# A change to a kernel

A Trainium2 kernel in raw Bass for eight cores. Each change is traced through the code before it is run; then its result is given, and at the end why.

## The inputs

From the reference program:

~~~python
kernel_name = 'mk_seq_preln_d2_jaxref_r8_b1bc8b'
~~~

The reference program's inputs, by name, type and shape, before any split over the cores:

~~~text
L0_attn_x: float32 [8, 256, 128]
L0_attn_Wqkv: float32 [128, 384]
L0_attn_Wproj: float32 [128, 128]
L0_attn_cascade_w: float32 [15]
L0_ffn_w1_w: float32 [512, 128]
L0_ffn_w1_s: float32 [512]
L0_ffn_w2_w: float32 [512, 128]
L0_ffn_w2_s: float32 [512]
L0_ffn_h1_w: float32 [512, 512]
L0_ffn_h1_s: float32 [512]
L0_ffn_h2_w: float32 [512, 512]
L0_ffn_h2_s: float32 [512]
L0_ffn_w3_w: float32 [128, 512]
L0_ffn_w3_s: float32 [128]
L1_attn_W_q: float32 [128, 128]
L1_attn_W_k: float32 [128, 128]
L1_attn_W_v: float32 [128, 128]
L1_attn_W_o: float32 [128, 128]
L1_attn_R: float32 [8, 16]
L1_ffn_gate_w: float32 [128, 8]
L1_ffn_gate_b: float32 [8]
L1_ffn_w1: float32 [8, 128, 512]
L1_ffn_w3: float32 [8, 128, 512]
L1_ffn_w2: float32 [8, 512, 128]
~~~

## The kernel

This version passes the check below. Parts that the changes do not touch are left out, as marked.

~~~python
from contextlib import ExitStack
import numpy as np
import concourse.bass as bass
from concourse import mybir
ALU = mybir.AluOpType
ACT = mybir.ActivationFunctionType
F32 = mybir.dt.float32
BF16 = mybir.dt.bfloat16
I32 = mybir.dt.int32
AX = mybir.AxisListType
P = 128
NCORES, T, D = 8, 256, 128
TB = T // P
BANK = 512
H, HD = 16, 8
HID = 512
HT = HID // P
C, CP = 25, 32
# ... lines 19 to 23 left out
HG = 4
NG = H // HG
E = 8
EPS = 1e-5
SCALE = float(1.0 / np.sqrt(HD))
BIG = 1e30
Q_SLOTS = (0, 0, 0, 1, 1, 2)
# ... lines 31 to 36 stand in the diff
class Resident:
    pass
class NormSemaphores:
    pass
# ... lines 41 to 43 left out
class LayerNorm:
    def __init__(self, nc, r, turn, tp, idle):
        self.nc, self.r, self.turn, self.tp, self.idle = nc, r, turn, tp, idle
    def vector(self, dve):
        nc, r, turn, sems = self.nc, self.r, self.turn, self.r.norm_sems
        half_var, deviation, guess, product, root = (r.norm_small[:, i, :] for i in range(5))
        for tb in range(TB):
# ... lines 51 to 55 left out
        for tb in range(TB):
# ... lines 57 to 59 left out
        nc.vector.tensor_scalar(half_var, r.norm_moments[:, :, 1], EPS, -0.5, ALU.add, ALU.mult).then_inc(sems.var_ready, 1)
# ... lines 61 to 64 left out
        nc.vector.tensor_tensor(root, guess, half_var, ALU.mult).then_inc(sems.refined, 1)
        dve.wait_ge(sems.refined, 3 * turn + 1)
        nc.vector.tensor_tensor(product, root, guess, ALU.mult).then_inc(sems.refined, 1)
        dve.wait_ge(sems.refined, 3 * turn + 2)
        nc.vector.scalar_tensor_tensor(root, product, 1.5, guess, ALU.add, ALU.mult).then_inc(sems.refined, 1)
        dve.wait_ge(sems.refined, 3 * turn + 3)
        for tb in range(TB):
            nc.vector.tensor_scalar(r.xn[:, tb, :], r.x[:, tb, :], r.norm_moments[:, tb, 0:1], root[:, tb:tb + 1],
                                    ALU.subtract, ALU.mult).then_inc(sems.normed, 1)
        dve.wait_ge(sems.turned, TB * turn + 2)
        nc.vector.tensor_copy(r.xnT[:, P:T], self.tp[:, 1, 0:P])
    def tensor(self, pe):
# ... lines 77 to 79 left out
        for tb in range(TB):
            pe.wait_ge(sems.normed, TB * turn + tb + 1)
            nc.tensor.transpose(self.tp[:, tb, 0:P], r.xn[:, tb, :], r.ident[:]).then_inc(sems.turned, 1)
    def scalar(self, act):
        nc, r, turn, sems = self.nc, self.r, self.turn, self.r.norm_sems
        act.wait_ge(r.consts_ready, 1)
# ... lines 86 to 121 left out
def project_rotated(nc, r):
    with ExitStack() as ctx:
        def sem(name):
            return ctx.enter_context(nc.semaphore(f"p0_{name}"))
# ... lines 126 to 143 left out
        def _(dve):
            dve.wait_ge(r.rot_loaded, 16)
            for s in range(2):
                dve.wait_ge(projected, s + 1)
                nc.vector.tensor_tensor(straight[:, s, :], pp[:, 2 * s, 0:T], r.rot[:, s, 0, :], ALU.mult).then_inc(multiplied, 1)
                nc.vector.tensor_tensor(crossed[:, s, :], pp[:, 2 * s + 1, 0:T], r.rot[:, s, 1, :],
                                        ALU.mult).then_inc(multiplied, 1)
# ... lines 151 to 162 left out
def cascade_attention(nc, r, a):
    with ExitStack() as ctx:
        def sb(name, shape, dt=F32):
            return ctx.enter_context(nc.sbuf_tensor(f"ca_{name}", shape, dt))
        def sem(name):
            return ctx.enter_context(nc.semaphore(f"ca_{name}"))
# ... lines 169 to 174 left out
        probT = sb("probT", [P, 2, 3 * P])
# ... lines 176 to 182 left out
        ps = ctx.enter_context(nc.psum_tensor("ca_ps", [P, 2, BANK], F32))
        pb = ctx.enter_context(nc.psum_tensor("ca_pb", [P, BANK], F32))
        pt = ctx.enter_context(nc.psum_tensor("ca_pt", [P, 2, BANK], F32))
        po = ctx.enter_context(nc.psum_tensor("ca_po", [P, TB, H, HD], F32))
        pf = ctx.enter_context(nc.psum_tensor("ca_pf", [P, TB, BANK], F32))
        (scored, scores_copied, bias_ready, maxed, exped, inverted, mixed, turned, probT_copied, weighed,
         all_inverted, normed, attn_turned, attnT_copied, projected) = (sem(n) for n in (
             "scored scores_copied bias_ready maxed exped inverted mixed turned probT_copied weighed "
             "all_inverted normed attn_turned attnT_copied projected").split())
        block = ctx.enter_context(nc.Block())
        norm = LayerNorm(nc, r, 1, pt, pb[:])
        @block.sync
        def _(sp):
            load_rest(sp, r, a)
# ... lines 197 to 207 stand in the diff
                pe.wait_ge(r.masked, h + 1)
                if h >= 2:
                    pe.wait_ge(scores_copied, h - 1)
                for tb in range(TB):
                    mine = slice(AT[tb].stop - P, AT[tb].stop)
                    nc.tensor.matmul(ps[:, h % 2, AT[tb]], r.queries[:, h, tb * P:(tb + 1) * P], r.kT[:, 0:KEYS[tb]],
                                     start=True, stop=False, skip_group_check=True)
                    last = nc.tensor.matmul(ps[:, h % 2, mine], r.ident_b[:], r.causal[:], start=False, stop=True,
                                            skip_group_check=True)
                last.then_inc(scored, 1)
            def bias(h):
                for n, tb in enumerate(ORDER):
                    pe.wait_ge(mixed, TB * (h - 1) + n + 1)
                    last = nc.tensor.matmul(pb[:, 0:KEYS[tb]], mix[:, (h - 1) % 2, tb:tb + 1].broadcast_to((P, P)),
                                            prob[:, (h - 1) % 2, AT[tb]], start=(n == 0), stop=(n == TB - 1),
                                            skip_group_check=True)
                last.then_inc(bias_ready, 1)
            def turn(h):
                pe.wait_ge(exped, TB * (h + 1))
# ... lines 227 to 230 left out
                last.then_inc(turned, 1)
            def weigh(h):
                pe.wait_ge(probT_copied, h + 1)
                own = slice(h * HD, (h + 1) * HD)
                nc.tensor.matmul(po[:, 0, h, :], probT[:, h % 2, 0:P], r.v0[:, 0, own], start=True, stop=True,
                                 skip_group_check=True)
                nc.tensor.matmul(po[:, 1, h, :], probT[:, h % 2, P:2 * P], r.v0[:, 0, own], start=True, stop=False,
                                 skip_group_check=True)
                nc.tensor.matmul(po[:, 1, h, :], probT[:, h % 2, 2 * P:3 * P], r.v0[:, 1, own], start=False, stop=True,
                                 skip_group_check=True).then_inc(weighed, 1)
# ... lines 241 to 252 left out
            for tb in range(TB):
                pe.wait_ge(normed, tb + 1)
                nc.tensor.transpose(pt[:, tb, 0:P], attn[:, tb, :], r.ident[:]).then_inc(attn_turned, 1)
# ... lines 256 to 282 left out
        def _(dve):
            def peak(h):
# ... lines 285 to 328 left out
def feed_forward(nc, r):
    with ExitStack() as ctx:
        def sb(name, shape, dt=F32):
            return ctx.enter_context(nc.sbuf_tensor(f"ff_{name}", shape, dt))
        def sem(name):
            return ctx.enter_context(nc.semaphore(f"ff_{name}"))
# ... lines 335 to 340 left out
        up, gated, first, summed, gelued, out_ready, out_scaled = (
# ... lines 342 to 345 left out
        def _(pe):
            pe.wait_ge(r.ff_w_loaded, 16 * 10)
            for f in range(HT):
                own = slice(f * P, (f + 1) * P)
                nc.tensor.matmul(pu[:, f, 0:T], r.w1T[:, own], r.xnT[:], start=True, stop=True)
                nc.tensor.matmul(pu[:, f, T:2 * T], r.w2T[:, own], r.xnT[:], start=False, stop=True,
                                 skip_group_check=True).then_inc(up, 1)
# ... lines 353 to 401 left out
def project_hashed(nc, r):
    with ExitStack() as ctx:
        def sem(name):
            return ctx.enter_context(nc.semaphore(f"p1_{name}"))
# ... lines 406 to 436 left out
def clustered_attention(nc, r):
    with ExitStack() as ctx:
        def sb(name, shape, dt=F32):
            return ctx.enter_context(nc.sbuf_tensor(f"cl_{name}", shape, dt))
        def sem(name):
            return ctx.enter_context(nc.semaphore(f"cl_{name}"))
        def per_group(name):
            return [sem(f"{name}{g}") for g in range(NG)]
# ... lines 445 to 447 left out
        LAG = 2
        steps = [(n, n % NG) for n in range(rounds * NG)]
# ... lines 450 to 460 left out
        W = HG * CP
        ROUNDS = TOP // 8
        GP = HG * TB
        GIVEN = HG * (HD + 1)
        cent_own = sb("cent_own", [P, H * CP])
# ... lines 466 to 471 left out
        work = sb("work", [P, NG, T])
        best = sb("best", [P, NG, TOP])
        mass = sb("mass", [P, NG])
        base = sb("base", [P, NG, T])
        baseT = sb("baseT", [P, NG, T])
        labelT_f = sb("labelT_f", [P, NG, T])
# ... lines 478 to 485 stand in the diff
        factor = sb("factor", [P, TB, HG])
        picked = sb("picked", [P, TB, HG, HD])
        attn = sb("attn", [P, TB, D])
        attnT = sb("attnT", [P, TB, P])
        ps = ctx.enter_context(nc.psum_tensor("cl_ps", [P, 2, BANK], F32))
        pst = ctx.enter_context(nc.psum_tensor("cl_pst", [P, 2, BANK], F32))
        pm = ctx.enter_context(nc.psum_tensor("cl_pm", [P, NG, T], BF16))
        pw = ctx.enter_context(nc.psum_tensor("cl_pw", [P, TB, T], F32))
        po_bank = ctx.enter_context(nc.psum_tensor("cl_po", [P, BANK], F32))
        po = po_bank[:, 0:TB * HG * CP].rearrange("p (t j c) -> p t j c", t=TB, c=CP)
        pbase = ctx.enter_context(nc.psum_tensor("cl_pbase", [P, BANK], F32))
        bits_at = (pm[:, :, 0:P], pw[:].rearrange("p b t -> p (b t)").bitcast(BF16).rearrange("p (g t) -> p g t", g=NG)[:, :, 0:P])
        pn = po_bank[:]
        pl = (pw[:, 0, :], pst[:, 0, 0:T], pst[:, 1, 0:T], pw[:, 1, :])
        def group_labels(g, tb):
            return r.label[:, tb, g * HG:(g + 1) * HG, :].rearrange("p h c -> p (h c)")
        sizes_at, rest_at, given_at = (slice(T, T + NG), slice(T, T + HG * HD), slice(T + HG * HD, T + HG * HD + TB * GIVEN))
        (labelled, counted, sized, filled_ready, inverted, averaged, moved, far, copied, leasts, split_steps, stored, bits_turned,
         bits_copied, by_tokens, q1_ready, v_ready) = (sem(n) for n in (
             "labelled counted sized filled_ready inverted averaged moved far copied leasts split_steps stored bits_turned "
             "bits_copied by_tokens q1_ready v_ready").split())
        (tallied, summed, cl_sized, size_inverted, scale_ready, cent_ready, labels_turned, labelT_copied, logits_ready, peaked,
         logit_maxed, softmaxed, total_inverted, base_ready, base_turned, base_copied, valued, masked, gave, kept, own_labels,
         bars) = (sem(n) for n in (
# ... lines 510 to 518 stand in the diff
        block = ctx.enter_context(nc.Block())
        norm = LayerNorm(nc, r, 3, ps, po_bank[:])
        @block.tensor
        def _(pe):
            def count(n, g):
# ... lines 524 to 527 left out
                heads = slice(g * HG, (g + 1) * HG)
                for tb in range(TB):
                    nc.tensor.matmul(ps[:, n % 2, 0:WC], r.bits[:, tb, heads, :, :].rearrange("p j e i -> p (j e i)"),
                                     r.label[:, tb, heads, 0:C], start=(tb == 0), stop=(tb == TB - 1))
# ... lines 532 to 580 left out
            def logits(g):
                pe.wait_ge(cent_ready, g + 1)
                if g in (1, 2):
                    pe.wait_ge(copied, len(steps) - 2 + g)
# ... lines 585 to 587 left out
            def turn_base(g):
# ... lines 589 to 591 left out
                for t in range(TB):
                    last = nc.tensor.transpose(pbase[:, t * P:(t + 1) * P], base[:, g, t * P:(t + 1) * P], r.ident[:])
                last.then_inc(base_turned, 1)
            def value(g):
# ... lines 596 to 602 stand in the diff
                pe.wait_ge(mass_given[g], 1)
                for t in range(TB):
                    last = nc.tensor.matmul(pbase[:, given_at][:, t * GIVEN:(t + 1) * GIVEN], labelT_f[:, g, t * P:(t + 1) * P],
# ... lines 606 to 648 stand in the diff
                if g:
                    pe.wait_ge(picked_ready, g)
                for tb in range(TB):
# ... lines 652 to 658 stand in the diff
                count(n, g)
                if n == 0:
                    turn_bits()
                if n == LAG - 1:
                    project_by_tokens(0)
                if n == LAG:
                    pe.wait_ge(bits_copied, TB)
                if n >= LAG:
                    distance(*steps[n - LAG])
                if n == LAG + 1:
                    project_by_tokens(1)
            pe.wait_ge(v_ready, 1)
# ... lines 671 to 684 left out
            for g in range(1, NG):
                tally(g)
            for g in range(1, NG):
                turn_labels(g)
# ... lines 689 to 695 stand in the diff
                score(h)
            keep_warm(nc, r, po_bank[:], 5)
            pe.wait_ge(labelT_copied, 2)
            turn_parts(0)
            keep_warm(nc, r, po_bank[:], 2)
            pe.wait_ge(softmaxed, NG)
            for g in range(NG):
                first, more = g * HG, g + 1 < NG
                if g:
                    weigh(first - 1)
                scoreT(first)
# ... lines 707 to 731 left out
            for tb in range(TB):
                pe.wait_ge(out_ready, NG)
                nc.tensor.transpose(ps[:, tb, 0:P], attn[:, tb, :], r.ident[:]).then_inc(featuresT, 1)
            for tb in range(TB):
                pe.wait_ge(features_copied, TB)
                nc.tensor.matmul(pst[:, tb, 0:D], attnT[:, tb, :], r.wo1[:], start=True, stop=True).then_inc(projected, 1)
            norm.tensor(pe)
        @block.scalar
        def _(act):
            def sizes(n, g):
                act.wait_ge(counted, n + 1)
                if n >= 2:
                    act.wait_ge(inverted, n - 1)
                    act.wait_ge(filled_ready, n - 1)
                nc.scalar.activation(size[:, n % 2, :], ps[:, n % 2, WC:WC + C], ACT.Copy, bias=EMPTY).then_inc(sized, 1)
            def copy_distance(n, g):
# ... lines 748 to 750 left out
                nc.scalar.activation(dist[:, g, :], pst[:, n % 2, 0:TB * WC], ACT.Copy).then_inc(copied, 1)
# ... lines 752 to 756 left out
            def finish(g):
                act.wait_ge(total_inverted, g + 1)
                act.wait_ge(topped[g], 1)
                nc.scalar.activation(base[:, g, :], work[:, g, :], ACT.Relu, scale=total[:, g, 1:2]).then_inc(base_ready, 1)
            def copy_labels(first, last):
                act.wait_ge(labels_turned, last)
                nc.scalar.activation(labelT_f[:, first:last, :], pm[:, first:last, :], ACT.Copy).then_inc(labelT_copied, 1)
            def copy_base(g):
                act.wait_ge(base_turned, g + 1)
                nc.scalar.activation(baseT[:, g, :], pbase[:, 0:T], ACT.Copy).then_inc(base_copied, 1)
            def keep(g):
                act.wait_ge(gave, g + 1)
                dst = r.base_out[:, :, g * HG:(g + 1) * HG, :].rearrange("p t j d -> p t (j d)")
# ... lines 770 to 776 stand in the diff
                    act.wait_ge(weighed, h - 1)
                nc.scalar.activation(probT[:, h % 2, :, :].rearrange("p b t -> p (b t)"), pst[:, h % 2, :], ACT.Exp, scale=SCALE).then_inc(exped, 1)
            def copy_out(g):
# ... lines 780 to 786 stand in the diff
                    act.wait_ge(bits_turned, n + 1)
                    nc.scalar.activation(r.bitsT[:, :, n * P:(n + 1) * P], bits_at[n], ACT.Copy, scale=-1.0,
                                         bias=1.0).then_inc(bits_copied, 1)
                if n == LAG:
                    act.wait_ge(by_tokens, 1)
# ... lines 792 to 798 stand in the diff
                    copy_distance(*steps[n - LAG])
            n, g = steps[-LAG]
            copy_distance(n, g)
            copy_labels(0, 1)
# ... lines 803 to 808 left out
            for g in range(NG):
                first = g * HG
# ... lines 811 to 823 left out
            nc.scalar.activation(attnT[:, 0, :], ps[:, 0, 0:P], ACT.Copy).then_inc(features_copied, 1)
            norm.scalar(act)
        @block.gpsimd
        def _(pool):
            def fill(n, g):
# ... lines 829 to 831 left out
                nc.gpsimd.tensor_tensor(filled[:, n % 2, :].rearrange("p (j c) -> p j c", c=C), wide(size[:, n % 2, :]),
                                        r.own_heads[:].rearrange("p (j c) -> p j c", c=C), ALU.mult).then_inc(filled_ready, 1)
            def split_part(s, i):
                src = (r.q1T, r.k1T, r.q1)[s][:]
                to = [parts[:, s, m, :] if s < 2 else r.qtok[:, m, :, :].rearrange("p t d -> p (t d)") for m in range(3)]
                if i:
                    pool.wait_ge(split_steps, 4 * s + i)
                elif s == 2:
                    pool.wait_ge(q1_ready, 1)
                if i % 2 == 0:
                    op = nc.gpsimd.tensor_copy(to[i // 2], (src, left[:, s, :])[i // 2])
                else:
# ... lines 844 to 870 stand in the diff
                dve.wait_ge(sized, n + 1)
                nc.vector.reciprocal(rsize[:, n % 2, :], size[:, n % 2, :]).then_inc(inverted, 1)
            def average(n, g):
                dve.wait_ge(inverted, n + 1)
                nc.vector.tensor_tensor(fresh[:, n % 2, :].rearrange("p (j c) -> p j c", c=C),
                                        ps[:, n % 2, 0:WC].rearrange("p (j c) -> p j c", c=C), wide(rsize[:, n % 2, :]),
                                        ALU.mult).then_inc(averaged, 1)
            def move(n, g):
                dve.wait_ge(averaged, n + 1)
                dve.wait_ge(filled_ready, n + 1)
# ... lines 881 to 887 left out
            def label(n, g):
                dve.wait_ge(leasts, n + 1)
                nc.vector.tensor_tensor(r.label[:, :, g * HG:(g + 1) * HG, 0:C],
                                        dist[:, g, :].rearrange("p (t j c) -> p t j c", t=TB, c=C),
                                        least[:, g, :].rearrange("p (t j) -> p t j", t=TB).unsqueeze(3).broadcast_to(
                                            (P, TB, HG, C)), ALU.is_equal).then_inc(labelled, 1)
            def centroids(g):
                dve.wait_ge(summed, 1 if g == 0 else NG)
                own = slice(g * W, (g + 1) * W)
                nc.vector.tensor_tensor(cent_own[:, own], pn[:, own], r.head_mask[:, own], ALU.mult).then_inc(cent_ready, 1)
# ... lines 898 to 901 left out
            def invert_sizes(first, last):
                dve.wait_ge(cl_sized, 1 if first == 0 else 2)
                nc.vector.reciprocal(cl_rsize[:, first:last], cl_size[:, first:last]).then_inc(size_inverted, 1)
            def scales(first, last):
                dve.wait_ge(size_inverted, 1 if first == 0 else 2)
                nc.vector.tensor_scalar(scale[:, first:last], cl_rsize[:, first:last], SCALE, None, ALU.mult).then_inc(scale_ready, 1)
# ... lines 908 to 910 left out
            def scale_top(g):
                dve.wait_ge(peaked, g + 1)
                dve.wait_ge(scale_ready, 1 if g == 0 else 2)
                nc.vector.tensor_tensor(top_logit[:, g, 1:2], top_logit[:, g, 0:1], scale[:, g:g + 1],
                                        ALU.mult).then_inc(logit_maxed, 1)
# ... lines 916 to 918 left out
            def largest(g, i):
# ... lines 920 to 923 left out
                nc.vector.max(best[:, g, i * 8:(i + 1) * 8], (work if i else ex)[:, g, :]).then_inc(taken[g], 1)
            def take_out(g, i):
                dve.wait_ge(taken[g], 2 * i + 1)
                nc.vector.match_replace(work[:, g, :], best[:, g, i * 8:(i + 1) * 8], (work if i else ex)[:, g, :], -1.0).then_inc(
                    topped[g] if i == ROUNDS - 1 else taken[g], 1)
            def take(g, n):
                (largest, take_out)[n % 2](g, n // 2)
            def pick(g, between=(), first=0):
                between = list(between)
                for n in range(first, 2 * ROUNDS):
                    take(g, n)
                    if between:
# ... lines 936 to 943 stand in the diff
                dve.wait_ge(massed[g], 1)
                dve.wait_ge(total_inverted, g + 1)
                nc.vector.tensor_scalar(given[:, g, :, HD], r.pair_mask[:, :, HD], mass[:, g:g + 1], total[:, g, 1:2],
                                        ALU.mult, ALU.mult).then_inc(mass_given[g], 1)
            def mask(g):
                dve.wait_ge(valued, g + 1)
                nc.vector.tensor_tensor(given[:, g, :, 0:HD], pbase[:, rest_at].rearrange("p (j d) -> p j d", d=HD),
                                        r.pair_mask[:, :, 0:HD], ALU.mult).then_inc(masked, 1)
            def peaks(h):
                g, j = h // HG, h % HG
                dve.wait_ge(scored, h + 1)
# ... lines 955 to 968 stand in the diff
            def factors(g):
                dve.wait_ge(kept, g + 1)
                dve.wait_ge(den_inverted, g + 1)
                nc.vector.tensor_tensor(factor[:], rden[:], r.base_out[:, :, g * HG:(g + 1) * HG, HD], ALU.mult).then_inc(factored, 1)
            def exact_part(g):
                dve.wait_ge(factored, g + 1)
                nc.vector.tensor_tensor(picked[:], po[:, :, :, 0:HD], factor[:].unsqueeze(3).broadcast_to((P, TB, HG, HD)),
                                        ALU.mult).then_inc(picked_ready, 1)
            def add_rest(g):
                dve.wait_ge(picked_ready, g + 1)
                nc.vector.tensor_tensor(attn[:, :, g * HG * HD:(g + 1) * HG * HD].rearrange("p t (j d) -> p t j d", d=HD),
                                        picked[:], r.base_out[:, :, g * HG:(g + 1) * HG, 0:HD], ALU.add).then_inc(out_ready, 1)
# ... lines 981 to 997 left out
            label(*before_last)
# ... lines 999 to 1002 left out
            label(*last)
            pick(0, [lambda: invert_total(0), lambda: centroids(1), lambda: centroids(2), lambda: centroids(3),
                     lambda: count_tokens(1, NG), lambda: invert_sizes(1, NG), lambda: scales(1, NG)])
            top(1)
# ... lines 1007 to 1013 stand in the diff
                    peaks(g * HG + j)
                    for stage, other in beside[j] if g == 0 else ():
                        stage(other)
# ... lines 1017 to 1033 left out
            nc.vector.tensor_copy(attnT[:, 1, :], ps[:, 1, 0:P]).then_inc(features_copied, 1)
            for tb in range(TB):
                dve.wait_ge(projected, tb + 1)
                nc.vector.tensor_tensor(r.x[:, tb, :], r.x[:, tb, :], pst[:, tb, 0:D], ALU.add).then_inc(r.x_made, 1)
            norm.vector(dve)
def mixture(nc, r, out_dram):
    with ExitStack() as ctx:
        def sb(name, shape, dt=F32):
            return ctx.enter_context(nc.sbuf_tensor(f"me_{name}", shape, dt))
        def sem(name):
            return ctx.enter_context(nc.semaphore(f"me_{name}"))
        DEEP = 5
        LAG = 4
# ... lines 1047 to 1049 left out
        rest = sb("rest", [P, TB, 2 * E])
# ... lines 1051 to 1061 left out
        logits_ready, step, exped, up, gated, mult, used, added = (
# ... lines 1063 to 1067 left out
        def _(pe):
# ... lines 1069 to 1075 left out
            def down(u):
# ... lines 1077 to 1080 left out
                for tb in range(TB):
                    last = nc.tensor.matmul(po[:, e % 2, tb * D:(tb + 1) * D], hid[:, u % DEEP, tb * P:(tb + 1) * P],
                                            r.e_w2[:, e * HT + f, :], start=(f == tb == 0), stop=(f == HT - 1),
                                            skip_group_check=True)
# ... lines 1085 to 1107 left out
        def _(dve):
# ... lines 1109 to 1132 left out
            def softmax_logits():
                dve.wait_ge(exped, 1)
# ... lines 1135 to 1138 left out
                nc.vector.tensor_tensor(prob[:, :, 0:E], prob[:, :, 0:E], wide(rtotal), ALU.mult).then_inc(step, 1)
            def two_best():
# ... lines 1141 to 1146 left out
                for n in range(TB):
                    nc.vector.match_replace(rest[:, n, :], seek[:, n, :], prob[:, n, :], -2.0).then_inc(step, 1)
            def weights():
                dve.wait_ge(step, 13)
                nc.vector.tensor_tensor(picked[:], rest[:, :, 0:E], prob[:, :, 0:E], ALU.not_equal).then_inc(step, 1)
# ... lines 1152 to 1155 left out
                nc.vector.tensor_tensor(share[:], prob[:, :, 0:E], wide(rpair), ALU.mult).then_inc(step, 1)
                dve.wait_ge(step, 17)
                nc.vector.tensor_tensor(comb[:], share[:], picked[:], ALU.mult).then_inc(step, 1)
# ... lines 1159 to 1170 left out
            for e in range((len(units) - 1 - LAG) // HT, E):
                add_expert(e)
        @block.sync
        def _(sp):
            for tb in range(TB):
                sp.wait_ge(added, (E - 1) * TB + tb + 1)
                sp.dma_start(out_dram[tb * P:(tb + 1) * P, :], r.x[:, tb, :]).then_inc(r.out_stored, 16)
            sp.wait_ge(r.out_stored, 16 * TB)
# ... lines 1179 to 1186 stand in the diff
    sp.dma_start(r.ident[:], a["ident"]).then_inc(r.ident_loaded, 16)
    sp.dma_start(r.rot[:], a["rot"]).then_inc(r.rot_loaded, 16)
    sp.dma_start(r.cascade[:], a["L0_attn_cascade_w"].unsqueeze(0).broadcast_to((P, H - 1))).then_inc(r.cascade_loaded, 16)
    for dst, name in ((r.head_rows, "head_rows"), (r.ident_b, "ident_b"), (r.causal, "causal"), (r.wo0, "L0_attn_Wproj")):
        sp.dma_start(dst[:], a[name]).then_inc(r.attn_w_loaded, 16)
def load_rest(sp, r, a):
    for dst, name in ((r.w1T, "w1T"), (r.w2T, "w2T"), (r.s1, "w1_scale"), (r.s2, "w2_scale"), (r.sh1, "h1_scale"),
                      (r.sh2, "h2_scale")):
        sp.dma_start(dst[:], a[name]).then_inc(r.ff_w_loaded, 16)
    for dst, name in ((r.h1T, "h1T"), (r.h2T, "h2T"), (r.w3T, "w3T")):
        sp.dma_start(dst[:], a[name].rearrange("(k p) o -> p k o", p=P)).then_inc(r.ff_w_loaded, 16)
    sp.dma_start(r.s3[:], a["L0_ffn_w3_s"].unsqueeze(0).broadcast_to((P, D))).then_inc(r.ff_w_loaded, 16)
    for i, name in enumerate(("L1_attn_W_q", "L1_attn_W_k", "L1_attn_W_v")):
        sp.dma_start(r.wqkv1[:, i * D:(i + 1) * D], a[name]).then_inc(r.attn1_w_loaded, 16)
    sp.dma_start(r.wo1[:], a["L1_attn_W_o"]).then_inc(r.attn1_w_loaded, 16)
# ... lines 1202 to 1209 stand in the diff
    sp.dma_start(r.e_w2[:], a["L1_ffn_w2"].rearrange("e (k p) d -> p (e k) d", p=P)).then_inc(r.moe_w_loaded, 16)
    sp.dma_start(r.gate_w[:], a["L1_ffn_gate_w"]).then_inc(r.moe_w_loaded, 16)
    sp.dma_start(r.gate_b[:], a["L1_ffn_gate_b"].unsqueeze(0).broadcast_to((P, E))).then_inc(r.moe_w_loaded, 16)
def turn_rotary_weights(nc, pool, r):
    pool.wait_ge(r.wqkv0_loaded, 16)
    for odd in range(2):
        for s in range(2):
            src = r.wqkv0[:, s * D:(s + 1) * D].rearrange("p (h i e) -> p h i e", i=HD // 2, e=2)[:, :, :, odd]
            dst = r.wrot[:, odd, s, :].rearrange("p (h a i) -> p h a i", a=2, i=HD // 2)
            nc.gpsimd.tensor_copy(dst, src.unsqueeze(2).broadcast_to((P, H, 2, HD // 2))).then_inc(r.rotary_weights, 1)
def program(nc, a, out):
    with ExitStack() as ctx:
        def sb(name, shape, dt=F32):
            return ctx.enter_context(nc.sbuf_tensor(name, shape, dt))
        r = Resident()
        r.x, r.xn, r.xnT = sb("x", [P, TB, D]), sb("xn", [P, TB, D]), sb("xnT", [P, T])
        r.ident, r.ident_b, r.causal = sb("ident", [P, P]), sb("ident_b", [P, P], BF16), sb("causal", [P, P], BF16)
# ... lines 1227 to 1229 left out
        r.wqkv0, r.wo0, r.rot = sb("wqkv0", [P, 3 * D]), sb("wo0", [P, D]), sb("rot", [P, 2, 2, T])
        r.wrot, r.cascade = sb("wrot", [P, 2, 2, D]), sb("cascade", [P, H - 1])
        r.cascade_t = sb("cascade_t", [P, H - 1])
        r.head_rows = sb("head_rows", [P, H])
        r.qT, r.kT, r.v0 = sb("qT", [P, T]), sb("kT", [P, T]), sb("v0", [P, TB, D])
        r.queries = sb("queries", [P, H, T])
        r.w1T, r.w2T = sb("w1T", [P, HID]), sb("w2T", [P, HID])
        r.h1T, r.h2T = sb("h1T", [P, HT, HID]), sb("h2T", [P, HT, HID])
        r.w3T, r.s3 = sb("w3T", [P, HT, D]), sb("s3", [P, D])
        r.s1, r.s2, r.sh1, r.sh2 = (sb(n, [P, HT]) for n in ("s1", "s2", "sh1", "sh2"))
# ... lines 1240 to 1256 stand in the diff
        r.gate_w, r.gate_b = sb("gate_w", [P, E]), sb("gate_b", [P, E])
        def sem(name):
            return ctx.enter_context(nc.semaphore(name))
        r.x_loaded, r.ident_loaded, r.masks_loaded = sem("x_loaded"), sem("ident_loaded"), sem("masks_loaded")
        r.wqkv0_loaded, r.rot_loaded, r.cascade_loaded = sem("wqkv0_loaded"), sem("rot_loaded"), sem("cascade_loaded")
        r.attn_w_loaded, r.ff_w_loaded, r.attn1_w_loaded = sem("attn_w_loaded"), sem("ff_w_loaded"), sem("attn1_w_loaded")
        r.hash_loaded, r.moe_w_loaded = sem("hash_loaded"), sem("moe_w_loaded")
        r.out_stored, r.warm_ready = sem("out_stored"), sem("warm_ready")
        r.x_made, r.norm_sems = sem("x_made"), NormSemaphores()
        (r.norm_sems.stats_ready, r.norm_sems.aggregated, r.norm_sems.var_ready, r.norm_sems.rooted, r.norm_sems.guessed, r.norm_sems.refined,
         r.norm_sems.normed, r.norm_sems.turned) = (
# ... lines 1268 to 1273 stand in the diff
        feed_forward(nc, r)
        project_hashed(nc, r)
        clustered_attention(nc, r)
        mixture(nc, r, out)
def shape_constants():
    f, bf = np.float32, mybir.dt.np(BF16)
    k = {}
    k["ident"] = np.eye(P, dtype=f)
    k["ident_b"] = np.eye(P, dtype=bf)
    q, s = np.arange(P)[:, None], np.arange(P)[None, :]
    k["causal"] = np.where(s > q, -BIG, 0.0).astype(bf)
    inv = (f(1) / np.power(f(10000), np.arange(0, HD, 2, dtype=f) / f(HD))).astype(f)
    rot = np.zeros((P, 2, 2, T), f)
    for h in range(H):
        ang = np.outer(np.arange(T, dtype=f), inv * f(10000.0 ** (h / H))).T
        cos, sin = np.cos(ang), np.sin(ang)
        rows = slice(h * HD, (h + 1) * HD)
        rot[rows, 1, 0] = np.concatenate([cos, sin])
        rot[rows, 1, 1] = np.concatenate([-sin, cos])
    rot[:, 0] = rot[:, 1] * f(SCALE)
    k["rot"] = rot
    init = (np.arange(C) * (T - 1) / (C - 1)).astype(np.int64)
    pick = np.zeros((P, TB, H, CP), bf)
    for c, t in enumerate(init):
        pick[t % P, t // P, :, c] = 1
    k["first_labels"] = pick
    rows = np.zeros((4, HG * TB, C), f)
    rows[0], rows[1], rows[2], rows[3] = GRID / 4, ROUND, -ROUND, np.arange(C) * 2.0 ** -20
# ... lines 1302 to 1316 stand in the diff
    from concourse.bass_utils import run_bass_kernel_spmd
    given = {n: np.ascontiguousarray(v) for n, v in inputs.items()}
    for short in ("w1", "w2", "h1", "h2", "w3"):
        given[short + "T"] = np.ascontiguousarray(given[f"L0_ffn_{short}_w"].T)
    for short in ("w1", "w2", "h1", "h2"):
        given[short + "_scale"] = np.ascontiguousarray(given[f"L0_ffn_{short}_s"].reshape(HT, P).T)
# ... lines 1323 to 1334 left out
~~~

## The check

Each version is built for the chip and then run in the instruction-level simulator with its race detector on. The run must end, and the outputs must be finite and agree with the reference within bounds. A version can fail by a data race, a semaphore race, a deadlock, NaN or inf, wrong values, a read of memory that it has not written, or a refusal by the build. The simulator fills memory that was never written with NaN and refuses most reads of bytes that still belong to an earlier tile. The race detector takes semaphore waits and drains, with what follows from them, as order. Queue order serves between TensorE's matmuls and transposes, except in the row-tile case below; on another engine it does not order a compute instruction's write after an earlier compute instruction's read, whatever the distance. It also counts as data races, when nothing orders them, two engines on one PSUM bank and 32-partition quadrant, reads included; two matmuls from different row tiles of one tiling mode into one bank and quadrant; and two Pool instructions in which different Q7 cores both read or both write the same 16 partitions, the cores being counted from each operand's start partition. A wait on an engine's compute instruction covers its earlier compute instructions. Most reads of SBUF or PSUM bytes last written under another tensor's name are refused, padding included.

## Change 1, to the kernel above

~~~diff
--- before.py
+++ after.py
@@ -31,6 +31,8 @@
 K_SLOTS = (0, 1, 2, 0, 1, 0)
 SLOTS = len(Q_SLOTS)
 KROWS = HD * SLOTS
+QK_AT = (CP, 2 * CP, 0, 0)
+PARTS = 3
 BESIDE_PEAKS = (0, 1, 0, 0)
 EARLY = 2
 NORM_FILLERS = (11, 8, 13, 13)
@@ -197,11 +199,15 @@
         @block.gpsimd
         def _(pool):
             mask_queries(nc, pool, r, EARLY, H)
-            nc.gpsimd.memset(r.v32[:], 0.0).then_inc(r.consts_ready, 1)
-            pool.wait_ge(r.consts_ready, 3)
-            nc.gpsimd.memset(r.v32[:, :, :, HD:HD + 1], 1.0)
             nc.gpsimd.memset(r.spread[:], 0.0)
             nc.gpsimd.memset(r.ones_b[:], 1.0)
+            nc.gpsimd.memset(r.qs[:], 0.0).then_inc(r.stacks_cleared, 1)
+            nc.gpsimd.memset(r.ks[:], 1.0).then_inc(r.stacks_cleared, 1)
+            nc.gpsimd.memset(r.v128[:], 0.0).then_inc(r.stacks_cleared, 1)
+            pool.wait_ge(r.stacks_cleared, 3)
+            for h in range(H):
+                at = (h % HG) * CP + HD
+                nc.gpsimd.memset(r.v128[:, :, h, at:at + 1], 1.0)
         @block.tensor
         def _(pe):
             def score(h):
@@ -478,8 +484,6 @@
         given = sb("given", [P, NG, HG, HD + 1])
         peak = sb("peak", [P, NG, GP])
         rest = sb("rest", [P, NG, GP])
-        part = sb("part", [P, NG, P // GP, GP], BF16)
-        rows = sb("rows", [3 * GP, NG, P], BF16)
         probT = sb("probT", [P, 2, TB, T])
         outT = sb("outT", [P, 2, T])
         rden = sb("rden", [P, TB, HG])
@@ -510,9 +514,9 @@
              "tallied summed cl_sized size_inverted scale_ready cent_ready labels_turned labelT_copied logits_ready peaked "
              "logit_maxed softmaxed total_inverted base_ready base_turned base_copied valued masked gave kept own_labels "
              "bars").split())
-        (cleared, scored, maxed, peak_split, parts_ready, turned, rows_ready, scoredT, exped, weighed, outT_copied, out_turned,
+        (v_placed, scored, maxed, peak_split, parts_ready, turned, rows_ready, scoredT, exped, weighed, outT_copied, out_turned,
          den_inverted, factored, picked_ready, out_ready, featuresT, features_copied, projected) = (sem(n) for n in (
-             "cleared scored maxed peak_split parts_ready turned rows_ready scoredT exped weighed outT_copied out_turned "
+             "v_placed scored maxed peak_split parts_ready turned rows_ready scoredT exped weighed outT_copied out_turned "
              "den_inverted factored picked_ready out_ready featuresT features_copied projected").split())
         taken, topped, massed, mass_given = (per_group(n) for n in ("taken", "topped", "massed", "mass_given"))
         final = len(steps) - NG + 1
@@ -596,7 +600,7 @@
                 pe.wait_ge(base_copied, g + 1)
                 for t in range(TB):
                     last = nc.tensor.matmul(pbase[:, rest_at].rearrange("p (j d) -> p j d", d=HD), baseT[:, g, t * P:(t + 1) * P],
-                                            r.v32[:, t, g * HG:(g + 1) * HG, 0:HD], start=(t == 0), stop=(t == TB - 1))
+                                            r.v1[:, t, g * HG:(g + 1) * HG, :], start=(t == 0), stop=(t == TB - 1))
                 last.then_inc(valued, 1)
             def give(g):
                 pe.wait_ge(masked, g + 1)
@@ -606,43 +610,37 @@
                                             given[:, g, :, :].rearrange("p j d -> p (j d)"), start=True, stop=True)
                 last.then_inc(gave, 1)
             def score(h):
-                g = h // HG
                 pe.wait_ge(own_labels, h + 1)
-                pe.wait_ge(bars, g + 1)
+                pe.wait_ge(bars, h + 1)
                 if h >= 2:
                     pe.wait_ge(maxed, h - 1)
                 for tb in range(TB):
-                    own = slice(tb * P, (tb + 1) * P)
-                    nc.tensor.matmul(ps[:, h % 2, tb * T:(tb + 1) * T], r.qs[:, h, own], r.ks[:, h, :], start=True, stop=False)
-                    last = nc.tensor.matmul(ps[:, h % 2, tb * T:(tb + 1) * T], r.labelT[:, h, own], r.bar[:, g, :], start=False, stop=True)
+                    last = nc.tensor.matmul(ps[:, h % 2, tb * T:(tb + 1) * T], r.qs[:, h, tb * P:(tb + 1) * P], r.ks[:, h, :],
+                                            start=True, stop=True)
                 last.then_inc(scored, 1)
             def turn_parts(g):
                 pe.wait_ge(parts_ready, g + 1)
                 if g:
-                    pe.wait_ge(rows_ready, g)
-                nc.tensor.transpose(pm[:, 0, 0:P], part[:, g, :, :].rearrange("p a n -> p (a n)"), r.ident_b[:]).then_inc(turned, 1)
+                    pe.wait_ge(rows_ready, g * HG)
+                for tb in range(TB):
+                    last = nc.tensor.transpose(pm[:, 0, tb * P:(tb + 1) * P], group_labels(g, tb), r.ident_b[:])
+                last.then_inc(turned, 1)
             def scoreT(h):
-                g, j = h // HG, h % HG
-                pe.wait_ge(rows_ready, g + 1)
+                pe.wait_ge(rows_ready, h + 1)
                 if h >= 2:
                     pe.wait_ge(exped, h - 1)
                 for kb in range(TB):
-                    d = pst[:, h % 2, kb * T:(kb + 1) * T]
-                    own = slice(kb * P, (kb + 1) * P)
-                    nc.tensor.matmul(d, r.ks[:, h, own], r.qs[:, h, :], start=True, stop=False, skip_group_check=True)
-                    nc.tensor.matmul(d, r.bar[:, g, own], r.labelT[:, h, :], start=False, stop=False, skip_group_check=True)
-                    for tb in range(TB):
-                        last = nc.tensor.matmul(d[:, tb * P:(tb + 1) * P], r.row_pick[:, j * TB + tb, :], rows[:, g, :],
-                                                start=False, stop=(tb == TB - 1), skip_group_check=True)
+                    last = nc.tensor.matmul(pst[:, h % 2, kb * T:(kb + 1) * T], r.ks[:, h, kb * P:(kb + 1) * P], r.qs[:, h, :],
+                                            start=True, stop=True)
                 last.then_inc(scoredT, 1)
             def weigh(h):
                 g, j = h // HG, h % HG
                 pe.wait_ge(exped, h + 1)
-                if j == 0 and g:
-                    pe.wait_ge(outT_copied, g)
+                if j == 0 and g >= 2:
+                    pe.wait_ge(outT_copied, g - 1)
                 for kb in range(TB):
-                    last = nc.tensor.matmul(pw[j * CP:(j + 1) * CP, 0, :], r.v32[:, kb, h, :], probT[:, h % 2, kb, :],
-                                            start=(kb == 0), stop=(kb == TB - 1), skip_group_check=True)
+                    last = nc.tensor.matmul(pw[:, g % 2, :], r.v128[:, kb, h, :], probT[:, h % 2, kb, :],
+                                            start=(j == kb == 0), stop=(j == HG - 1 and kb == TB - 1))
                 last.then_inc(weighed, 1)
             def turn_out(g):
                 pe.wait_ge(outT_copied, g + 1)
@@ -652,7 +650,7 @@
                     last = nc.tensor.transpose(po[:, tb, :, :].rearrange("p j c -> p (j c)"), outT[:, g % 2, tb * P:(tb + 1) * P],
                                                r.ident[:])
                 last.then_inc(out_turned, 1)
-            pe.wait_ge(r.masks_loaded, 16 * 7)
+            pe.wait_ge(r.masks_loaded, 16 * 5)
             for n, g in steps:
                 if n >= LAG:
                     offset(n - LAG)
@@ -689,7 +687,8 @@
             for g in range(1, NG):
                 logits(g)
             keep_warm(nc, r, po_bank[:], 8)
-            pe.wait_ge(r.stacks_loaded, 16 * 2 * SLOTS)
+            pe.wait_ge(r.stacks_loaded, 16 * 2 * HG * SLOTS)
+            pe.wait_ge(v_placed, HG)
             pe.wait_ge(averaged, len(steps))
             idle = pst[:, 0, :]
             for h in range(HG):
@@ -770,7 +769,9 @@
                 nc.scalar.activation(dst, pbase[:, given_at].rearrange("p (t n) -> p t n", t=TB), ACT.Copy).then_inc(kept, 1)
             def copy_rows(g):
                 act.wait_ge(turned, g + 1)
-                nc.scalar.activation(rows[:, g, :], pm[0:3 * GP, 0, 0:P], ACT.Copy).then_inc(rows_ready, 1)
+                for j in range(HG):
+                    own = slice(j * CP, (j + 1) * CP)
+                    nc.scalar.activation(r.qs[own, g * HG + j, :], pm[own, 0, :], ACT.Copy).then_inc(rows_ready, 1)
             def exps(h):
                 act.wait_ge(scoredT, h + 1)
                 if h >= 2:
@@ -780,7 +781,7 @@
                 act.wait_ge(weighed, (g + 1) * HG)
                 if g >= 2:
                     act.wait_ge(out_turned, g - 1)
-                nc.scalar.activation(outT[:, g % 2, :], pw[:, 0, :], ACT.Copy).then_inc(outT_copied, 1)
+                nc.scalar.activation(outT[:, g % 2, :], pw[:, g % 2, :], ACT.Copy).then_inc(outT_copied, 1)
             for n, g in steps:
                 sizes(n, g)
                 if n < TB:
@@ -792,7 +793,7 @@
                     nc.scalar.activation(r.q1[:], po_bank[:, 0:TB * D], ACT.Copy).then_inc(q1_ready, 1)
                 if n == LAG + 2:
                     act.wait_ge(by_tokens, 2)
-                    nc.scalar.activation(r.v32[:, :, :, 0:HD],
+                    nc.scalar.activation(r.v1[:],
                                          po_bank[:, TB * D:2 * TB * D].rearrange("p (t h d) -> p t h d", t=TB, h=H),
                                          ACT.Copy).then_inc(v_ready, 1)
                 if n >= LAG:
@@ -844,27 +845,48 @@
                     op = nc.gpsimd.tensor_tensor((left[:, s, :], to[2])[i // 2], (src, left[:, s, :])[i // 2], to[i // 2],
                                                  ALU.subtract)
                 op.then_inc(split_steps, 1)
-            pool.wait_ge(r.masks_loaded, 16 * 7)
+            def place_values(j):
+                if j == 0:
+                    pool.wait_ge(v_ready, 1)
+                nc.gpsimd.tensor_copy(r.v128[:, :, j::HG, j * CP:j * CP + HD], r.v1[:, :, j::HG, :]).then_inc(v_placed, 1)
+            pool.wait_ge(r.masks_loaded, 16 * 5)
             for n, g in steps:
                 fill(n, g)
                 if LAG <= n < LAG + 3 * 4:
                     split_part((n - LAG) // 4, (n - LAG) % 4)
-            nc.gpsimd.memset(part[:], 0.0).then_inc(cleared, 1)
+                elif LAG + 3 * 4 <= n < LAG + 3 * 4 + HG:
+                    place_values(n - LAG - 3 * 4)
             for g in range(NG):
                 pool.wait_ge(labelT_copied, 1 if g == 0 else 2)
+                if g == 0:
+                    pool.wait_ge(filled_ready, len(steps))
+                else:
+                    pool.wait_ge(bars, g * HG)
                 for j in range(HG):
-                    nc.gpsimd.tensor_scalar(r.labelT[:, g * HG + j, :], labelT_f[:, g, :], r.own_head[:, j:j + 1], 1.0, ALU.mult,
-                                            ALU.mult).then_inc(own_labels, 1)
+                    own = slice(j * CP, (j + 1) * CP)
+                    if j:
+                        pool.wait_ge(own_labels, g * HG + j)
+                    nc.gpsimd.tensor_copy(r.qs[own, g * HG + j, :], labelT_f[own, g, :]).then_inc(own_labels, 1)
+                pool.wait_ge(own_labels, (g + 1) * HG)
+                pool.wait_ge(topped[g], 1)
+                for j in range(HG):
+                    own = slice(j * CP, j * CP + C)
+                    if j:
+                        pool.wait_ge(bars, g * HG + j)
+                    nc.gpsimd.tensor_scalar(r.ks[own, g * HG + j, :], work[own, g, :], 0.0, -BIG, ALU.is_ge, ALU.mult).then_inc(bars, 1)
         @block.sync
         def _(sp):
             for s in range(2):
                 sp.wait_ge(split_steps, 4 * (s + 1))
                 sp.dma_start(r.parts_dram[s].rearrange("a p t -> p a t"), parts[:, s, :, :]).then_inc(stored, 16)
             sp.wait_ge(stored, 16 * 2)
+            sp.wait_ge(r.stacks_cleared, 2)
             for s, (dst, slots) in enumerate(((r.qs, Q_SLOTS), (r.ks, K_SLOTS))):
                 for i, part in enumerate(slots):
-                    sp.dma_start(dst[i * HD:(i + 1) * HD, :, :],
-                                 r.parts_dram[s, part].rearrange("(h d) t -> d h t", d=HD)).then_inc(r.stacks_loaded, 16)
+                    for j in range(HG):
+                        at = QK_AT[j] + i * HD
+                        sp.dma_start(dst[at:at + HD, j::HG, :], r.parts_dram[s, part].rearrange(
+                            "(g j d) t -> j d g t", j=HG, d=HD)[j]).then_inc(r.stacks_loaded, 16)
         @block.vector
         def _(dve):
             def invert(n, g):
@@ -936,8 +958,6 @@
                         between.pop(0)()
                 for step in between:
                     step()
-                dve.wait_ge(topped[g], 1)
-                nc.vector.tensor_scalar(r.bar[:, g, :], work[:, g, :], 0.0, -BIG, ALU.is_ge, ALU.mult).then_inc(bars, 1)
             def give_mass(g):
                 dve.wait_ge(taken[g], 2 * ROUNDS - 1)
                 nc.vector.tensor_reduce(mass[:, g:g + 1], best[:, g, :], AX.X, ALU.add).then_inc(massed[g], 1)
@@ -955,14 +975,16 @@
                 nc.vector.tensor_reduce(peak[:, g, j * TB:(j + 1) * TB], ps[:, h % 2, :].rearrange("p (b t) -> p b t", b=TB), AX.X, ALU.max,
                                         negate=True).then_inc(maxed, 1)
             def split_peaks(g):
+                to = [r.label[:, :, g * HG:(g + 1) * HG, C + m].rearrange("p t j -> p j t") for m in range(PARTS)]
+                whole, first = (v.rearrange("p (j t) -> p j t", t=TB) for v in (peak[:, g, :], rest[:, g, :]))
                 dve.wait_ge(maxed, (g + 1) * HG)
-                nc.vector.tensor_copy(part[:, g, 0, :], peak[:, g, :]).then_inc(peak_split, 1)
+                nc.vector.tensor_copy(to[0], whole).then_inc(peak_split, 1)
                 dve.wait_ge(peak_split, 3 * g + 1)
-                nc.vector.tensor_tensor(rest[:, g, :], peak[:, g, :], part[:, g, 0, :], ALU.subtract).then_inc(peak_split, 1)
+                nc.vector.tensor_tensor(first, whole, to[0], ALU.subtract).then_inc(peak_split, 1)
                 dve.wait_ge(peak_split, 3 * g + 2)
-                nc.vector.tensor_copy(part[:, g, 1, :], rest[:, g, :]).then_inc(peak_split, 1)
+                nc.vector.tensor_copy(to[1], first).then_inc(peak_split, 1)
                 dve.wait_ge(peak_split, 3 * g + 3)
-                nc.vector.tensor_tensor(part[:, g, 2, :], rest[:, g, :], part[:, g, 1, :], ALU.subtract).then_inc(parts_ready, 1)
+                nc.vector.tensor_tensor(to[2], first, to[1], ALU.subtract).then_inc(parts_ready, 1)
             def invert_den(g):
                 dve.wait_ge(out_turned, g + 1)
                 nc.vector.reciprocal(rden[:], po[:, :, :, HD]).then_inc(den_inverted, 1)
@@ -1007,7 +1029,6 @@
             top(2)
             scale_top(1)
             beside = ((top, 3), (scale_top, 2)), ((scale_top, 3),), (), ()
-            dve.wait_ge(cleared, 1)
             for g in range(NG):
                 early = 0
                 for j in range(HG):
@@ -1179,8 +1200,8 @@
 ARRAYS = ["x", "L0_attn_Wqkv", "L0_attn_Wproj", "L0_attn_cascade_w", "w1T", "w1_scale", "w2T", "w2_scale",
           "h1T", "h1_scale", "h2T", "h2_scale", "w3T", "L0_ffn_w3_s", "L1_attn_W_q", "L1_attn_W_k", "L1_attn_W_v",
           "L1_attn_W_o", "L1_attn_R", "L1_ffn_gate_w", "L1_ffn_gate_b", "L1_ffn_w1", "L1_ffn_w3", "L1_ffn_w2",
-          "ident", "ident_b", "causal", "rot", "first_labels", "grid_rows", "head_mask", "pair_mask", "row_pick",
-          "head_rows", "own_head", "own_heads"]
+          "ident", "ident_b", "causal", "rot", "first_labels", "grid_rows", "head_mask", "pair_mask",
+          "head_rows", "own_heads"]
 def load_first(sp, r, a):
     sp.dma_start(r.x[:], a["x"].rearrange("(t p) d -> p t d", p=P)).then_inc(r.x_loaded, 16)
     sp.dma_start(r.wqkv0[:], a["L0_attn_Wqkv"]).then_inc(r.wqkv0_loaded, 16)
@@ -1202,8 +1223,8 @@
     sp.wait_ge(r.consts_ready, 2)
     for h in range(H):
         sp.dma_start(r.hash_rows[h * HD:(h + 1) * HD, h * BITS:(h + 1) * BITS], a["L1_attn_R"]).then_inc(r.hash_loaded, 16)
-    for dst, name in ((r.label, "first_labels"), (r.grid, "grid_rows"), (r.own_heads, "own_heads"), (r.own_head, "own_head"),
-                      (r.head_mask, "head_mask"), (r.pair_mask, "pair_mask"), (r.row_pick, "row_pick")):
+    for dst, name in ((r.label, "first_labels"), (r.grid, "grid_rows"), (r.own_heads, "own_heads"),
+                      (r.head_mask, "head_mask"), (r.pair_mask, "pair_mask")):
         sp.dma_start(dst[:], a[name]).then_inc(r.masks_loaded, 16)
     for dst, name in ((r.e_w1, "L1_ffn_w1"), (r.e_w3, "L1_ffn_w3")):
         sp.dma_start(dst[:], a[name].rearrange("e p f -> p e f")).then_inc(r.moe_w_loaded, 16)
@@ -1240,17 +1261,16 @@
         r.wqkv1, r.wo1 = sb("wqkv1", [P, 3 * D]), sb("wo1", [P, D])
         r.q1T, r.k1T, r.q1 = sb("q1T", [P, T]), sb("k1T", [P, T]), sb("q1", [P, TB * D])
         r.qtok = sb("qtok", [P, 3, TB, D], BF16)
-        r.v32 = sb("v32", [P, TB, H, CP])
+        r.v1 = sb("v1", [P, TB, H, HD])
         r.hash_rows = sb("hash_rows", [P, H * BITS])
         r.bits, r.bitsT = sb("bits", [P, TB, H, 2, BITS], BF16), sb("bitsT", [P, NG, T])
-        r.label, r.labelT = sb("label", [P, TB, H, CP], BF16), sb("labelT", [P, H, T], BF16)
+        r.label = sb("label", [P, TB, H, CP], BF16)
         r.grid, r.ones_b, r.spread = sb("grid", [P, 4, TB * HG * C], BF16), sb("ones_b", [P, CP], BF16), sb("spread", [P, NG, HG * C])
         r.own_heads = sb("own_heads", [P, HG * C])
         r.head_mask, r.pair_mask = sb("head_mask", [P, H * CP]), sb("pair_mask", [P, HG, HD + 1])
-        r.own_head, r.bar = sb("own_head", [P, HG]), sb("bar", [P, NG, T], BF16)
         r.base_out = sb("base_out", [P, TB, H, HD + 1])
-        r.qs, r.ks = sb("qs", [KROWS, H, T], BF16), sb("ks", [KROWS, H, T], BF16)
-        r.row_pick = sb("row_pick", [3 * HG * TB, HG * TB, P], BF16)
+        r.qs, r.ks = sb("qs", [P, H, T], BF16), sb("ks", [P, H, T], BF16)
+        r.v128 = sb("v128", [P, TB, H, P])
         r.parts_dram = nc.dram_tensor("qk_parts", [2, 3, P, T], BF16, kind="Internal").ap()
         r.e_w1, r.e_w3 = sb("e_w1", [P, E, HID]), sb("e_w3", [P, E, HID])
         r.e_w2 = sb("e_w2", [P, E * HT, D])
@@ -1268,6 +1288,7 @@
              sem(f"norm_{n}") for n in "stats_ready aggregated var_ready rooted guessed refined normed turned".split())
         r.masked = sem("masked")
         r.consts_ready, r.rotary_weights, r.stacks_loaded = sem("consts_ready"), sem("rotary_weights"), sem("stacks_loaded")
+        r.stacks_cleared = sem("stacks_cleared")
         normalise_input(nc, r, a)
         project_rotated(nc, r)
         cascade_attention(nc, r, a)
@@ -1302,15 +1323,9 @@
     k["grid_rows"] = np.tile(rows.reshape(1, 4, -1), (P, 1, 1)).astype(bf)
     own = np.arange(P)[:, None] // CP == np.arange(HG)[None, :]
     k["own_heads"] = np.repeat(own, C, axis=1).astype(f) * f(2.0 ** -60)
-    k["own_head"] = own.astype(f)
     k["head_rows"] = (np.arange(P)[:, None] // HD == np.arange(H)[None, :]).astype(f)
     k["head_mask"] = np.repeat(k["head_rows"], CP, axis=1)
     k["pair_mask"] = own[:, :, None].astype(f) * np.ones((1, 1, HD + 1), f)
-    GP = HG * TB
-    row = np.zeros((3 * GP, GP, P), bf)
-    for n in range(GP):
-        row[n::GP, n] = 1
-    k["row_pick"] = row
     return k
 def kernel(**inputs):
     import concourse.bacc as bacc
~~~

### Trace

1. Hunks in order.
 - Constants: `QK_AT`, `PARTS`.
 - Cascade Pool block: `v32` memsets go; `qs`, `ks`, `v128` memsets come, with `stacks_cleared`; one `consts_ready` increment goes.
 - `part` and `rows` go; `cleared` becomes `v_placed`.
 - `value` reads `v1`; `score` and `scoreT` become one K=128 matmul per block; `turn_parts` transposes label tiles into `pm`; `weigh` writes `pw[:, g % 2, :]`.
 - `masks_loaded` wait 7 becomes 5; `stacks_loaded` target becomes 16·2·HG·SLOTS.
 - ACT: `copy_rows`, `copy_out`, the `v1` write. Pool: `place_values`, labels into `qs`, bars into `ks`. SP: 48 stack loads.
 - DVE: bar leaves `pick`; `split_peaks` writes label columns 25..27. Arrays, tiles and constants follow.

2. Does removing a `consts_ready` increment starve a wait? The old Pool wait for 3 followed its own increment, so two increments come from elsewhere. The printed remaining waits ask for 1 and 2. Closed on the printed lines.

3. Cascade memsets: `qs`, `ks`, `v128` bring `stacks_cleared` to 3; Pool waits for 3, then writes ones at `(h % HG) * CP + HD`, columns 8, 40, 72, 104. The write-after-write is ordered. All start at partition 0, so each Q7 core keeps its own 16 partitions.

4. Stack rows, KROWS = 48. j=0: rows 32..79, own labels 0..31. j=1: rows 64..111, own 32..63. j=2: rows 0..47, own 64..95. j=3: rows 0..47, own 96..127. None overlap. Other rows hold `qs` = 0 against `ks` = 1, product 0. The source `"(g j d) t -> j d g t"`[j] is [8, 4, 256] and the destination `[at:at+8, j::4, :]` is [8, 4, 256]. SP waits `stacks_cleared` 2 first.

5. Counts: 2·6·4 = 48 DMAs give 768, and PE waits 16·2·4·6 = 768. Masks: five DMAs, waits 16·5. `v_placed` gets four increments, and PE waits for 4.

6. `place_values(j)` runs at n = 14..17. ACT fires `v_ready` at n = 4, and Pool waits for it at j=0. Heads j, j+4, j+8, j+12 receive columns j·32..j·32+7, beside the one at j·32+8. The operands have three free dims. Are four calls certain? `len(steps)` is a multiple of 4; the old n < 14 bound needs at least 16 steps but does not prove 18. If too few, `v_placed` would stick; `rounds` is left out. The range was evidently chosen inside the loop, but the printed lines do not prove it.

7. Pool cores: copies start at 32j, so core 0 handles partition 32 where a full operation uses core 2. For g=0 Pool waits `filled_ready` = len(steps). With at least 20 steps, this covers the n=17 placement, since the last fill is n ≥ 19. Inside, j=1 waits `own_labels` 1, and j=3 waits 3. Before bars it waits for 4. Bars j=1 waits `bars` 1; g=1 begins with `bars` 4; g=3 begins with 12. Each pair is ordered.

8. Bars: `topped[g]` covers the last `match_replace` into `work`. Rows j·32..j·32+24 of `ks` become -1e30 or -0; rows 25..27 stay 1. The compare and multiply here are legal on these SBUF slices of 25 partitions with a start at 0/32/64/96. PE's `score(h)` waits `bars` h+1 and `own_labels` h+1; h=0 needs 1, h=7 needs 8, h=15 needs 16. Deadlock question: apart from its own counts and `labelT_copied`, Pool waits in this loop only for `topped`, produced by `take_out`, which does not itself wait for bars. No cycle in the printed lines.

9. Label columns 25..27: does DVE overwrite them while PE tallies or transposes? `split_peaks(0)` waits `maxed` 4, whose `peaks` wait `scored`, and `scored` follows all tallies and `turn_labels` on PE. `labelT_f` was taken with zero padding, so `score` adds 0·1 there. The to[m] view is [P, HG, TB], matching peak index j·TB+t.

10. `turn_parts(g)` waits `parts_ready`, then writes 2·128 bf16 columns of `pm`, a 2048-byte bank. For g=1 it waits `rows_ready` 4, for g=3 12: ACT has finished reading. `copy_rows` puts rows j·32..j·32+31 into head g·4+j. Columns 28..31 are zero, so `ks` = 1 adds nothing, and three parts add minus the peak. All `score` reads of these `qs` rows precede `turned`. `scoreT(h)` waits `rows_ready` h+1. The second `start=True` in a `pst` bank clears bits only, as the Trainium skill's PSUM page states, and the first half is already complete.

11. `weigh`: `v128` is zero outside its own columns, so accumulating four heads with one start at j=kb=0 gives 128 right rows. The next group's start clears bits of a complete group only. The -1e30 bars make exp zero, so no NaN arises.

12. Bank question: `pw` is [P, 2, 256] fp32 = 2048 bytes, so both `g % 2` halves share one bank. The old `weigh(4)` waited `outT_copied` 1; the new one waits nothing from it, and `weigh(8)` waits 1 only. The Trainium skill's PSUM page makes a TensorE write beside a ScalarE read of the same bank and quadrant a collision, even at disjoint columns. Can `weigh(4)` meet `copy_out(0)`? `weigh(4)` waits `exped` 5. If ACT issues `copy_out(0)` before `exps(4)`, that wait covers the read. If after, nothing printed orders them, unless `turn_out(0)` comes first on PE.

13. The deciding ACT lines 811-823 and PE lines 707-731 are left out. The printed PE lines issue `weigh(first - 1)` before `scoreT(first)`, so `copy_out(g-1)` becomes ready before `exps(first)`; an ACT order matching that closes the hazard, but this is unconfirmed.

14. `outT`: `copy_out(2)` waits `out_turned` 1, the correct reuse. `v1` is read after the PE wait on `v_ready`.

15. Space per partition: out go v32 4096, labelT 8192, bar 2048, row_pick 2048, part 1024, rows 1024, about 18.4 KB. In come v1 1024 and v128 16384. The footprint shrinks.

16. Weighing: layout, counts and arithmetic agree. The riskiest new access is the `weigh(4)` write into the shared `pw` bank beside `copy_out(0)`; only `pe.wait_ge(exped, h + 1)`, with `copy_out` ahead on ACT, closes it. If that order is otherwise, the first failure is a bank data race. The printed lines establish no certain fault, so a pass is forecast with real doubt.

Verdict before the run: it passes the check (chance of passing: 60 in 100).

### Result

The version passed the check.

## Why change 1 passed

A near version failed with a data race:

~~~text
RaceCondition: Serialization hazard (Pool instruction with Q7 core 2 reading SBUF partitions 32-47 then Pool instruction with Q7 core 0 reading SBUF partitions 32-47): the earlier instruction is Pool instruction #109 and engine Pool is only synchronized with Pool instructions through #108 when the current instruction issues; two Q7 cores both reading, or both writing, the same 16 SBUF partitions at the same time can corrupt data and hang the Pool engine (seen on trn2 hardware). Make the Pool engine wait for the earlier instruction's completion before it issues the current one.
Earlier instruction:
[cut]
~~~

From that version to this one:

~~~diff
--- before.py
+++ after.py
@@ -859,10 +859,19 @@
             for g in range(NG):
                 pool.wait_ge(labelT_copied, 1 if g == 0 else 2)
+                if g == 0:
+                    pool.wait_ge(filled_ready, len(steps))
+                else:
+                    pool.wait_ge(bars, g * HG)
                 for j in range(HG):
                     own = slice(j * CP, (j + 1) * CP)
+                    if j:
+                        pool.wait_ge(own_labels, g * HG + j)
                     nc.gpsimd.tensor_copy(r.qs[own, g * HG + j, :], labelT_f[own, g, :]).then_inc(own_labels, 1)
+                pool.wait_ge(own_labels, (g + 1) * HG)
                 pool.wait_ge(topped[g], 1)
                 for j in range(HG):
                     own = slice(j * CP, j * CP + C)
+                    if j:
+                        pool.wait_ge(bars, g * HG + j)
                     nc.gpsimd.tensor_scalar(r.ks[own, g * HG + j, :], work[own, g, :], 0.0, -BIG, ALU.is_ge, ALU.mult).then_inc(bars, 1)
         @block.sync
~~~

The easiest place to break was the new Pool work on partition slices. Each operand there starts at `j * CP`, and the Q7 cores are counted from that start, so partitions 32-47 belong to core 0 in a slice starting at 32 and to core 2 in a full-height operand. Pool does not order one instruction's cores against the next.

The near version lacked the `filled_ready`, `bars` and `own_labels` waits of this loop. Its message reports core 2, then core 0, both reading partitions 32-47, with the earlier instruction #109 not yet waited for. The earlier operand therefore starts at partition 0 and reaches partition 47, and the later one starts at 32. The message as printed names neither line. The slices of this loop that start at 0 hold at most 32 partitions, so the earlier instruction is a full-height one issued before the loop, and the later one is a slice with j=1.

In the passing version `pool.wait_ge(filled_ready, len(steps))` covers the fills and what Pool issued before the last of them, which is enough to remove the reported pair. `pool.wait_ge(own_labels, g * HG + j)` and `pool.wait_ge(bars, g * HG + j)` separate neighbouring slices. `pool.wait_ge(own_labels, (g + 1) * HG)` separates copies from bars, and `pool.wait_ge(bars, g * HG)` separates groups. The deciding rule comes from the message and the settled core count. The shared `pw` bank also stayed clean in the run.

On a chip. No chip run of this version is shown, and a pass in the simulator leaves that open.

The trace in hindsight. Step 7 decided it: it recounted the cores from the start partition and found a wait at each boundary.

Step 4 holds: for j=0 the stack rows are 32..79 and the labels use 0..31, and the other three heads do not overlap either. Recounted, the rows, the 768 and the four placements at n = 14..17 hold.

Step 15 holds too: 4096 + 8192 + 2048 + 2048 + 1024 + 1024 is 18432 bytes, against 17408 added; `qs` and `ks` keep their per-partition size.

Step 6 left `len(steps)` open and steps 12 and 13 rested on left-out ACT and PE lines; the pass settles both for the checker.

To carry over. When Pool instructions move to operands that start at different partitions, recount the Q7 cores from each start and look for a completion wait or a drain between every pair in which different cores both read or both write the same 16 partitions, including across loop and group boundaries.
